# A change to a kernel

A Trainium2 kernel in raw Bass. Each change is traced through the code before it is run; then its result is given, and at the end why.

## The inputs

From the reference program:

~~~python
kernel_name = 'mk_hybrid_d1_jaxref_r8_16f0fa'
~~~

The reference program's inputs, by name, type and shape:

~~~text
L0_attn_a_x: float32 [8, 512, 128]
L0_attn_a_in_proj_w: float32 [512, 128]
L0_attn_a_sel_proj_w: float32 [2072, 128]
L0_attn_a_out_proj_w: float32 [128, 512]
L0_attn_a_A_log: float32 [8]
L0_attn_a_dt_bias: float32 [8]
L0_attn_a_rms_weight: float32 [512]
L0_attn_b_in_proj_w: float32 [384, 128]
L0_attn_b_in_proj_b: float32 [384]
L0_attn_b_out_proj_w: float32 [128, 128]
L0_attn_b_out_proj_b: float32 [128]
L0_ffn_weight: float32 [128, 128]
L0_ffn_alpha: float32 [1]
L0_ffn_bias: float32 [128]
~~~

## The kernel

This version passes the check below. Parts that the changes do not touch are left out, as marked.

~~~python
from contextlib import ExitStack
import numpy as np
import concourse.bass as bass
from concourse import mybir
F32 = mybir.dt.float32
ALU = mybir.AluOpType
ACT = mybir.ActivationFunctionType
AX = mybir.AxisListType
BF16 = mybir.dt.bfloat16
F32R = mybir.dt.float32r
P = 128
NB = 8
# ... lines 13 to 15 left out
HH = 4
# ... lines 17 to 22 left out
BIAS_Q, BIAS_KV, BIAS_F, BIAS_O = 0, 4 * D, 8 * D, 12 * D
BIAS = 16 * D
SC = 48
COS, SIN, BAND, SW, CD = 0, 8, 16, 32, 40
EPS_LN, EPS_RMS = 1e-5, 1e-6
TERNARY = 0.7
TWO_PI = 2.0 * np.pi
ROUND = 1.5 * 2.0 ** 23
WARM_STATS, WARM_NORM, WARM_SCALARS, WARM_ANGLE, WARM_LAST = 4, 1, 4, 2, 2
USES = [[("T", g), ("F", g), ("T", 2 + g), ("KV", 2 * g), ("KV", 2 * g + 1), ("Q", g),
         ("T", 4 + g), ("O", g), ("T", 6 + g), ("F", 2 + g)] for g in range(2)]
VSTEPS = ["stats0", "var0", "stats1", "var1", "max", "sub", "sum", "rec", "onorm", "stats2", "var2"]
GSTEPS = ["ms", "rr"] + [f"{n}{k}" for k in range(3) for n in ("ve", "nm", "rs", "sh")]
XSTEPS = ["x1", "ffn0", "attn", "ffn1"]
# ... lines 37 to 43 stand in the diff
         "red1": 22.05, "Q1": 22.059, "prod2": 22.1, "prod3": 21.3, "red2": 22.55, "red3": 22.575,
         "softmax:0": 22.8, "exp:0": 22.833, "norms:0": 23.8, "prod4": 23.88, "prod5": 23.96, "red4": 24.225,
         "red5": 24.25, "prod6": 24.2, "prod7": 24.3, "tout4": 24.625, "red6": 24.675, "red7": 24.7,
         "onorm:0": 24.85, "prod8": 24.95, "prod9": 24.975, "T4": 25.095, "O0": 25.333, "red8": 25.48,
         "prod10": 25.56, "addO0": 25.76, "var2:0": 26.275, "red9": 26.375, "prod11": 22.9, "xn2:0": 26.5,
         "rs2:0": 26.5, "tout6": 26.542, "red10": 26.6, "red11": 26.625, "softmax:1": 26.75, "T6": 26.824,
         "F2": 27.19, "exp:1": 27.294, "addF2": 27.32, "prod12": 27.6, "prod13": 27.84, "red12": 28.125,
         "red13": 28.15, "norms:1": 28.325, "store:0": 28.458, "prod14": 28.0, "prod15": 28.1,
         "red14": 29.04, "red15": 29.08, "onorm:1": 29.12, "T5": 29.619, "O1": 29.667, "tout5": 29.706,
         "addO1": 30.025, "var2:1": 30.2, "rs2:1": 30.333, "xn2:1": 30.917, "T7": 31.429, "tout7": 31.471,
         "addF3": 31.64, "F3": 31.857, "store:1": 31.941}
ENDING = {f"{n}{m}" for m in range(2 * NB) for n in ("prod", "red")}
ENDING |= {f"{n}:{g}" for g in range(2) for n in ("qcopy", "softmax", "exp", "norms", "onorm", "var2", "rs2", "xn2", "store")}
ENDING |= {f"{n}{t}" for t in range(4, 8) for n in ("T", "tout")}
ENDING |= {f"{n}{w}{g + at}" for g in range(2) for n in ("", "add") for w, at in (("O", 0), ("F", 2))}
def place(pieces, name, emit):
    pieces.append((PLACE[name], emit, name in ENDING))
    pieces.sort(key=lambda piece: piece[0] % UNITS)
def first_chunk(c):
    return isinstance(c, int) and c == 0
def in_ending(c):
    return isinstance(c, int) and c == NC - 1
def at_span(pieces, c, k, low, high, first):
    for at, emit, ends in pieces:
# ... lines 68 to 74 left out
def run_chunks(eng, step, pieces, before_loop=None):
    for k in range(-LEAD, UNITS):
        step(0, k, pieces, first=True)
# ... lines 78 to 92 left out
def g_step(name, c):
    return len(GSTEPS) * c + GSTEPS.index(name) + 1
# ... lines 95 to 105 left out
PA = numbered(["scal_w"] + [n for c in range(NC) for n in (("xn", c, 0), ("T", c, 0), ("T", c, 1))] +
              [("W", 0), ("W", 2), "a", "abs", ("W", 1), "es", "ez", "lz", "alpha", ("W", 3), "w_out", ("W", 4), "dec", "cd", "suf",
               "rows_a", "rows", "mean", "sin", "packed", ("W", 6), ("W", 7)])
PV = numbered(["even", ("bn", 0), ("aggr", 0), ("bn", 1), ("aggr", 1), ("xn", 0, 1), ("bn", 2), ("aggr", 2), ("xn", 1, 1),
               ("bn", 3), ("aggr", 3), ("xn", 2, 1), ("scal", 0, 0), ("scal", 0, 1), ("xn", 3, 1), ("scal", 1, 0), ("scal", 1, 1),
# ... lines 111 to 116 left out
PG = numbered([n for c in range(NC) for n in (("ve", c), ("mean", c), ("rs", c), ("sh", c))] +
              ["rms", "above", "below", "tern"])
TV = numbered([("q", 0), ("q", 1), ("s", 0), ("q", 2), ("s", 1), ("s", 2), ("s", 3), ("max", 0), ("sub", 0), ("q", 4), ("s", 4),
# ... lines 120 to 122 left out
               ("xn", 0), ("xn", 1), ("ao", 2), ("st", 2), ("mv", 2), ("ao", 3), ("st", 3), ("mv", 3),
               ("af", 0), ("af", 1), ("xn", 2), ("xn", 3), ("af", 2), ("af", 3)])
# ... lines 125 to 134 left out
def hybrid_block(nc, x, in_w, sel_w, out_w, a_log, dt_bias, rms_w, qkv_w, qkv_b, ob_w, ob_b, f_w, f_alpha, f_b, out):
    ctx = ExitStack()
    with ctx:
        def sb(name, shape):
            return ctx.enter_context(nc.sbuf_tensor(name, shape, F32))
        def sem(name):
            return ctx.enter_context(nc.semaphore(name))
        def after(eng, s, count):
            if not isinstance(count, int) or count > 0:
                eng.wait_ge(s, count)
# ... lines 145 to 202 left out
        xres = area[:, 3072:4096].rearrange("p (s d) -> p s d", s=NB)
        xn = area[:, 4096:5120].rearrange("p (s d) -> p s d", s=NB)
# ... lines 205 to 214 left out
        eps_ln = sb("eps_ln", [P, NB])
        eps_rms = sb("eps_rms", [P, NB])
        rs_f = sb("rs_f", [P, NB])
        sh_f = sb("sh_f", [P, NB])
# ... lines 219 to 221 left out
        xt = two("xt", P)
        xt_hi_both = ctx.enter_context(nc.sbuf_tensor("xt_hi", [P, 2, P], F32R))
        xt_lo_both = ctx.enter_context(nc.sbuf_tensor("xt_lo", [P, 2, P], F32R))
        xt_hi, xt_lo = [xt_hi_both[:, k] for k in range(2)], [xt_lo_both[:, k] for k in range(2)]
# ... lines 226 to 244 left out
        oraw = sb("oraw", [P, NB, 132])
        q_last = sb("q_last", [P, 2, D])
        w_last = sb("w_last", [P, 3, AH * NB])
        wide = [turned[:, 1024 * k:1024 * k + 1024] for k in range(4)] + [prod[:, 0], prod[:, 1]] + arow
        ps = ctx.enter_context(nc.psum_tensor("ps", [P, 8, 512], F32))
        BK_B, BK_C, BK_T, BK_G, BK_Y, BK_F0, BK_M, BK_F1 = range(8)
        BK_F = (BK_F0, BK_F1)
        ld_x = [sem(f"ld_x{c}") for c in range(NC)]
        ld_scal, ld_sel, ld_w, ld_small = sem("ld_scal"), sem("ld_sel"), sem("ld_w"), sem("ld_small")
        ld_bias, bias_in, bias_split = sem("ld_bias"), sem("bias_in"), sem("bias_split")
# ... lines 255 to 261 stand in the diff
        b_pe, c_pe, u_pe, tb_pe, tc_pe, g_pe = (sem(n) for n in ("b_pe", "c_pe", "u_pe", "tb_pe", "tc_pe", "g_pe"))
        y_pe, s_pe, o_pe = sem("y_pe"), sem("s_pe"), sem("o_pe")
        l_dve, m_dve, yi_dve, y_dve = (sem(n) for n in ("l_dve", "m_dve", "yi_dve", "y_dve"))
        s_dve, q_dve, o_dve = (sem(n) for n in ("s_dve", "q_dve", "o_dve"))
        bs_act, c_act, bT_act, cT_act, u_act, ysq_act = (sem(n) for n in ("bs_act", "c_act", "bT_act", "cT_act", "u_act", "ysq_act"))
        band_pool, bn_pool, cn_pool, wu_pool = sem("band_pool"), sem("bn_pool"), sem("cn_pool"), sem("wu_pool")
        f_red, f_prod, g_prod = sem("f_red"), sem("f_prod"), sem("g_prod")
        fx_in, rows_free, f_pe, f_q, f_T, f_x, f_exp, f_v, f_g, f_n, f_row, f_weights = ([sem(f"{n}{g}") for g in range(2)] for n in (
            "fx_in", "rows_free", "f_pe", "f_q", "f_T", "f_x", "f_exp", "f_v", "f_g", "f_n", "f_row", "f_weights"))
        tv, ta, tp, tg, out_done = (sem(n) for n in ("end_vector", "end_scalar", "end_tensor", "end_gpsimd", "out_done"))
        block = ctx.enter_context(nc.Block())
        def bank(k):
            return ps[:, k, :]
        def half(g):
            return slice(4 * g, 4 * g + 4)
        def pair(p):
            return slice(2 * p, 2 * p + 2)
        bank_of = [7, 3, 0, 2, 7, 4, 7, 3]
        scal_bank = [(3, 4), (5, 6)]
        (Z, AZ, EZ, LZ, RZ, DT, ES, LAM, OM, GAM, DEL, V, NLA, ALPHA, BETA, SPARE, PHI, R1, R2, DEC, SUF, G1, DIF, TMP) = (
# ... lines 282 to 287 stand in the diff
            return a.rearrange("p (j h) -> p j h", h=H)
        @block.sync
        def _(sp):
            sp.dma_start(scal_raw, sel_w[2 * H * N + 3 * H - P:2 * H * N + 3 * H, :]).then_inc(ld_scal, 16)
            for c in range(NC):
                sp.dma_start(x_all[:, NB * c:NB * (c + 1), :], x_rows[c]).then_inc(ld_x[c], 16)
            def spread(v, n):
                return v.unsqueeze(0).broadcast_to([P, n])
            smalls = [(dtb[:], spread(dt_bias, H)), (alog[:], spread(a_log, H)),
                      (alpha_c[:], spread(f_alpha, 1))]
            for dst, src in smalls:
                sp.dma_start(dst, src).then_inc(ld_small, 16)
            with nc.allow_non_contiguous_dma("four columns of weights"):
                sp.dma_start(rms_c[:], rms_w.rearrange("(j p) -> p j", p=P)).then_inc(ld_small, 16)
            sp.dma_start(bias_row[0:3], qkv_b.rearrange("(r d) -> r d", d=D)).then_inc(ld_bias, 16)
            sp.dma_start(bias_row[3:4], f_b.unsqueeze(0)).then_inc(ld_bias, 16)
            sp.dma_start(bias_row[4:5], ob_b.unsqueeze(0)).then_inc(ld_bias, 16)
            for j in range(2):
                sp.dma_start(sel_raw[N // 2 * j:N // 2 * (j + 1)],
                             sel_w[0:2 * H * N, :].rearrange("(r p j) d -> j p r d", j=2, p=N // 2)[j]).then_inc(ld_sel, 16)
            for dst, src in [(in_raw, in_w.rearrange("(r p) d -> p r d", p=P)), (out_raw, out_w),
                             (qkv_raw, qkv_w.rearrange("(r p) d -> p r d", p=P)), (ob_raw, ob_w), (f_raw, f_w)]:
                sp.dma_start(dst, src).then_inc(ld_w, 16)
            def store_turned(c):
                sp.wait_ge(pa, PA["T", c, 1])
                sp.dma_start(xT_rows[NB * c:NB * (c + 1)].rearrange("j d t -> d j t"),
                             xnT[:, NB * c:NB * (c + 1), :]).then_inc(xT_stored if c else xT_first, 16)
            store_turned(0)
            store_turned(1)
            sp.wait_ge(xT_first, 16)
            for b in range(2):
                sp.dma_start(xt[b], xT_rows[b]).then_inc(xt_in[b], 16)
            store_turned(2)
            store_turned(3)
            def spread_bias(k):
                sp.wait_ge(bias_split, 5)
                for at, n, j, row in ((BIAS_Q, 1, 0, 0), (BIAS_KV, 2, 0, 1), (BIAS_KV, 2, 1, 2), (BIAS_F, 1, 0, 3), (BIAS_O, 1, 0, 4)):
                    sp.dma_start(bias3[k:k + 1, at:at + 4 * D].rearrange("o (r n d) -> o r n d", n=n, d=D)[:, :, j],
                                 bias_parts[k][row:row + 1].unsqueeze(1).broadcast_to([1, 4 // n, D])).then_inc(bias_in, 16)
            sp.wait_ge(pa, PA["rows"])
            for k in range(2):
                sp.dma_start(alpha_rows[P * k:P * (k + 1), :], rows_sb[:, 0, k, :]).then_inc(rows_stored, 16)
                sp.dma_start(decay_rows[P * k:P * (k + 1), :], rows_sb[:, 1, k, :]).then_inc(rows_stored, 16)
            def tile_loads(c, b):
# ... lines 332 to 338 stand in the diff
                             .broadcast_to([P, H * P])).then_inc(arow_in[i2], 16)
                after(sp, y_dve, 2 * (tile - 2) + 2)
                if has_state(c, 2 * (b - 2)):
                    after(sp, s_dve, 2 * (tile - 2) + 2)
                if not first_chunk(c) or b == NB - 1:
                    sp.dma_start(sct[i2], packed[:, tile, :]).then_inc(sct_in[i2], 16)
                rows = decay_of_tile[tile]
                for k in range(2):
                    sp.dma_start(drow[i2][64 * k:64 * k + 64].rearrange("p (r t) -> p r t", t=P),
                                 rows[k].unsqueeze(0).broadcast_to([64, 4, P])).then_inc(drow_in[i2], 16)
            sp.wait_ge(xT_stored, 16 * (NC - 1))
            sp.wait_ge(rows_stored, 64)
            for b in range(NB):
                if b == NB - 1:
                    sp.wait_ge(pv, PV["packed"])
                    sp.wait_ge(pa, PA["packed"])
# ... lines 355 to 357 left out
            with sp.Fori(1, NC - 1) as c:
# ... lines 359 to 362 left out
            for p in range(4):
                sp.wait_ge(tv, TV["af", p])
                sp.dma_start(out_rows[NC - 1][:, pair(p)], xres[:, pair(p)]).then_inc(out_done, 16)
            sp.wait_ge(out_done, 64)
        def f_alone(use, c):
            name = use[0] + str(use[1])
            return isinstance(c, int) and c == NC - 1 and PLACE[name] >= UNITS
# ... lines 370 to 392 left out
        def _(pool):
# ... lines 394 to 398 left out
            pool.memset(eps_ln[:], EPS_LN)
# ... lines 400 to 417 left out
            for c in range(NC):
                pool.wait_ge(pv, PV["aggr", c])
                start_tick(pool.tensor_scalar(rstd4[:, c], mv4[:, c, :, 1], 1.0, EPS_LN, ALU.mult, ALU.add), ("ve", c))
# ... lines 421 to 424 left out
                start_tick(pool.tensor_tensor(shift4[:, c], shift4[:, c], rstd4[:, c], ALU.mult), ("sh", c))
# ... lines 426 to 428 left out
            pool.wait_ge(ld_small, 64)
            start_tick(pool.tensor_scalar(rms_c[:], rms_c[:], float(np.sqrt(H * PD)), None, ALU.mult), "rms")
            pool.wait_ge(ld_bias, 48)
            pool.tensor_copy(bias_parts[0], bias_row).then_inc(bias_split, 1)
            pool.wait_ge(bias_split, 1)
            pool.tensor_tensor(bias_mid, bias_row, bias_parts[0], ALU.subtract).then_inc(bias_split, 1)
            pool.wait_ge(bias_split, 2)
            pool.tensor_copy(bias_parts[1], bias_mid).then_inc(bias_split, 1)
            pool.wait_ge(bias_split, 3)
            pool.tensor_tensor(bias_row, bias_mid, bias_parts[1], ALU.subtract).then_inc(bias_split, 1)
# ... lines 439 to 445 stand in the diff
            pool.wait_ge(pg, PG["below"])
            start_tick(pool.tensor_tensor(f_tern, f_abs, f_lo, ALU.subtract), "tern")
            def rotate(dst, by_cos, by_sin):
                out, zc, zs = (a.rearrange("p (h j n) -> p j h n", h=HH, j=2) for a in (dst, by_cos, by_sin))
                pool.tensor_tensor(out[:, 0], zc[:, 0], zs[:, 1], ALU.subtract)
                return pool.tensor_tensor(out[:, 1], zc[:, 1], zs[:, 0], ALU.add)
            def add_b(c, k):
                h, n = k % 2, UNITS * c + k
                pool.wait_ge(bs_act, n + 1)
                after(pool, tb_pe, n - 1)
                if has_state(c, k - 2):
                    after(pool, s_pe, n - 1)
                rotate(bn[h], bc[h], bs[h]).then_inc(bn_pool, 1)
            def band_of(c, k):
                h, i2, n = k % 2, (k // 2) % 2, UNITS * c + k
                if first_chunk(c):
                    pool.wait_ge(pv, PV["band"])
                scalars_ready(pool, c, k)
                after(pool, l_dve, n - 1)
                mask = bandm[:].rearrange("p (a k) -> p a k", k=2).unsqueeze(1).broadcast_to([P, HH, P // 2, 2])
                vals = scalars(c, k)[:, BAND + 2 * HH * h:BAND + 2 * HH * (h + 1)].rearrange("p (h k) -> p h k", k=2)
                pool.tensor_tensor(band[h].rearrange("p (h a k) -> p h a k", h=HH, k=2), mask,
                                  vals.unsqueeze(2).broadcast_to([P, HH, P // 2, 2]), ALU.mult).then_inc(band_pool, 1)
            def add_c(c, k):
                h, n = k % 2, UNITS * c + k
# ... lines 471 to 479 stand in the diff
                after(pool, s_pe, n - 1)
                if first_chunk(c):
                    pool.wait_ge(pv, PV["packed"])
                elif k < 0:
                    scalars_ready(pool, c, k)
                w = scalars(c, k)[:, SW + HH * h:SW + HH * h + HH].unsqueeze(2).broadcast_to([P, HH, PD])
                pool.tensor_tensor(wu[h].rearrange("p (h q) -> p h q", q=PD),
                                   u_nat[i2][:, HH * PD * h:HH * PD * (h + 1)].rearrange("p (h q) -> p h q", q=PD),
                                   w, ALU.mult).then_inc(wu_pool, 1)
            def rms_root(c, g):
                rr = rr_f[:, half(g)]
                pool.wait_ge(o_dve, NB * c + 4 * g + 4)
                pool.tensor_tensor(rr, oraw[:, half(g), D], eps_rms[:, half(g)], ALU.add).then_inc(f_g[g], 1)
                pool.wait_ge(f_g[g], g_step("ms", c))
                pool.tensor_tensor(rr, rr, mhalf[:, half(g)], ALU.pow).then_inc(f_g[g], 1)
            def ln_root(c, k, g):
                rs = rs_f[:, half(g)]
                pool.wait_ge(f_v[g], v_step(f"var{k}", c))
                pool.tensor_tensor(rs, mv_f[:, half(g), 1], eps_ln[:, half(g)], ALU.add).then_inc(f_g[g], 1)
                pool.tensor_scalar(sh_f[:, half(g)], mv_f[:, half(g), 0], -1.0, 0.0, ALU.mult, ALU.add).then_inc(f_g[g], 1)
                pool.wait_ge(f_g[g], g_step(f"ve{k}", c))
# ... lines 501 to 506 stand in the diff
                    pool.wait_ge(f_red, 2 * NB * c + ON_GPSIMD[at - 3] + 1)
                if m % NB < 4:
                    for part in range(2):
                        pool.wait_ge(f_q[part], 2 * c + 2)
                    pool.wait_ge(f_row[g], c + 1)
                    pool.tensor_tensor(by_row(g_ring[at % 3]), query_of(q_row[g]), ks, ALU.mult).then_inc(g_prod, 1)
                else:
                    pool.wait_ge(f_weights[g], c + 1)
                    weights = w_pair[g][:, P * (m % 4 - 2):P * (m % 4 - 1)].rearrange("p (h r) -> p h r", r=NB)
                    pool.tensor_tensor(g_ring[at % 3].rearrange("p (h d r) -> p h d r", r=NB, d=AD),
                                       weights.unsqueeze(2).broadcast_to([P, AH, AD, NB]),
                                       vals.rearrange("p (h d) r -> p h d r", d=AD), ALU.mult).then_inc(g_prod, 1)
            pieces = []
            for m in ON_GPSIMD:
                place(pieces, f"prod{m}", lambda c, m=m: f_product(c, m))
            for g in range(2):
# ... lines 523 to 528 stand in the diff
                    if ok(k - 1) and has_state(c, k - 1):
                        weigh_u(c, k - 1)
                    at_span(pieces, c, k, 0, 0.25, first)
                    if ok(k, 1):
                        add_c(c, k)
                    at_span(pieces, c, k, 0.25, 0.417, first)
                    if ok(k) and has_state(c, k):
                        weigh_u(c, k)
# ... lines 537 to 544 stand in the diff
                else:
                    if ok(k, 1):
                        add_c(c, k)
                    at_span(pieces, c, k, 0, 0.5, first)
                    if ok(k + 1, 1):
                        band_of(c, k + 1)
                    if ok(k + 1, 1):
                        add_b(c, k + 1)
                    at_span(pieces, c, k, 0.5, 1, first)
            add_b(0, 0)
# ... lines 555 to 570 left out
            def root_of(p):
                rs = rs_f[:, pair(p)]
                pool.wait_ge(tv, TV["mv", p])
                tick(pool.tensor_tensor(rs, mv_f[:, pair(p), 1], eps_ln[:, pair(p)], ALU.add), ("ve", p))
# ... lines 575 to 589 left out
        def _(act):
# ... lines 591 to 599 left out
            def x_high(c, b):
                act.wait_ge(xt_in[b % 2], 16 * (NB // 2 * c + b // 2 + 1))
                after(act, c_pe, 2 * (NB * c + b) - 2)
                evac(xt_hi[b % 2], xt[b % 2]).then_inc(xh_act, 1)
# ... lines 604 to 609 left out
            for c in range(NC):
                act.wait_ge(pg, PG["sh", c])
                after(act, pp, PP["T", c - 2, 0] if c >= 2 else 0)
                for b in range(NB // 2):
                    last = act.activation(xn_pro[c % 2][:, b], x_all[:, NB * c + b, :], ACT.Identity,
                                          bias=shift4[:, c, b:b + 1], scale=rstd4[:, c, b:b + 1])
                tick(last, ("xn", c, 0))
# ... lines 617 to 628 left out
            tick(act.activation(tiles(ES), scal[:, :, 8:16], ACT.Exp, scale=-1.0), "es")
            act.wait_ge(pv, PV["az"])
            tick(act.activation(EZ, AZ, ACT.Exp, scale=-1.0), "ez")
            act.wait_ge(pa, PA["ez"])
            tick(act.activation(LZ, EZ, ACT.Ln, bias=1.0), "lz")
# ... lines 634 to 639 left out
            for j in range(4):
                last = act.activation(w_out[:, j], bank(bank_of[5])[:, P * j:P * j + P], ACT.Copy, scale=rms_c[:, j:j + 1])
# ... lines 642 to 651 left out
            act.activation(fsm[:, 1:2], mean, ACT.Copy, scale=TERNARY / (D * D))
            tick(act.activation(fsm[:, 2:3], mean, ACT.Copy, scale=-TERNARY / (D * D)), "mean")
# ... lines 654 to 656 left out
            def u_out(c, k):
                i2, tile = (k // 2) % 2, NB * c + k // 2
                act.wait_ge(u_pe, tile + 1)
                after(act, y_pe, 2 * (tile - 2) + 2)
                if has_state(c, k - 4):
                    after(act, wu_pool, 2 * (tile - 2) + 2)
                evac(u_nat[i2], bank(BK_M)).then_inc(u_act, 1)
            def b_turn(c, k, part):
                h, i2, n = k % 2, (k // 2) % 2, UNITS * c + k
                if part == 0:
# ... lines 667 to 669 left out
                    after(act, bn_pool, n - 1)
                for q in (2 * part, 2 * part + 1):
                    for dst, at in ((bc, COS), (bs, SIN)):
                        last = act.activation(dst[h][:, N * q:N * q + N], bank(BK_B)[:, N * q:N * q + N], ACT.Copy,
                                              scale=scalars(c, k)[:, at + HH * h + q:at + HH * h + q + 1])
                if part == 1:
                    last.then_inc(bs_act, 1)
            def c_turn(c, k, part):
                h, i2, n = k % 2, (k // 2) % 2, UNITS * c + k
                if part == 0:
# ... lines 680 to 682 left out
                    after(act, cn_pool, n - 1)
                for q in (2 * part, 2 * part + 1):
                    for dst, at in ((cc_, COS), (cs, SIN)):
                        last = act.activation(dst[h][:, N * q:N * q + N], bank(BK_C)[:, N * q:N * q + N], ACT.Copy,
                                              scale=scalars(c, k)[:, at + HH * h + q:at + HH * h + q + 1])
                if part == 1:
                    last.then_inc(c_act, 1)
            def bT_out(c, k):
                h, n = k % 2, UNITS * c + k
                act.wait_ge(tb_pe, n + 1)
                after(act, g_pe, n - 1)
                evac(bT[h], bank(BK_T)).then_inc(bT_act, 1)
            def cT_out(c, k):
                h, n = k % 2, UNITS * c + k
                act.wait_ge(tc_pe, n + 1)
                after(act, y_pe, n - 1)
                evac(cT[h], bank(BK_T)).then_inc(cT_act, 1)
            def y_square(c, b):
                tile = NB * c + b
                act.wait_ge(y_dve, 2 * tile + 2)
                after(act, q_dve, tile)
# ... lines 704 to 713 left out
            def f_kv_out(c, q):
                after(act, f_red, 2 * NB * c)
                act.wait_ge(f_pe[q // 2], use_done(("KV", q), c))
                rows = f_bank(("KV", q), c).rearrange("p (s e) -> p s e", s=2)
                if in_ending(c) and q >= 2:
                    if q == 2:
                        act.wait_ge(f_pe[0], use_done(("Q", 0), c))
                        end_tick(evac(q_last[:, 0, :], q_bank(0)[:, 3 * D:4 * D]), ("qc", 0))
                    evac(ks[:, 2 * q:2 * q + 2, :], rows[:, :, 0:D]).then_inc(f_q[1], 1)
                    return
                evac(ks[:, 2 * q:2 * q + 2, :], rows[:, :, 0:D])
                if in_ending(c):
# ... lines 726 to 736 stand in the diff
            def f_softmax_exp(c, g):
                act.wait_ge(f_v[g], v_step("sub", c))
# ... lines 739 to 747 stand in the diff
                place(pieces, f"kvout{q}", lambda c, q=q: f_kv_out(c, q))
            def f_load(c, g):
                act.wait_ge(rows_free[g], 16 * c + 16)
                act.dma_start(xres[:, half(g)], x_rows[c][:, half(g)]).then_inc(fx_in[g], 16)
            def f_store(c, g):
                act.wait_ge(f_x[g], x_step("ffn1", c))
                act.dma_start(out_rows[c][:, half(g)], xres[:, half(g)]).then_inc(rows_free[g], 16)
            for g in range(2):
                place(pieces, f"qcopy:{g}", lambda c, g=g: f_query_row(c, g))
                place(pieces, f"exp:{g}", lambda c, g=g: f_softmax_exp(c, g))
                place(pieces, f"load:{g}", lambda c, g=g: f_load(c, g))
                place(pieces, f"store:{g}", lambda c, g=g: f_store(c, g))
# ... lines 760 to 804 left out
            act.wait_ge(xT_first, 16)
            act.wait_ge(xT_stored, 16 * (NC - 1))
# ... lines 807 to 823 left out
            def exp_of(g):
                act.wait_ge(tv, TV["sub", g])
                end_tick(act.activation(q_bank(g), att[:, 4 * P * g:4 * P * (g + 1)], ACT.Exp, scale=float(AD) ** -0.5), ("e", g))
# ... lines 827 to 840 left out
        def _(dve):
# ... lines 842 to 852 left out
            tick(dve.tensor_reduce(even[:], ident[:].rearrange("p (a k) -> p k a", k=2), AX.X, ALU.add), "even")
# ... lines 854 to 861 left out
            def normalised(c):
                dve.wait_ge(pg, PG["sh", c])
                after(dve, pp, PP["T", c - 2, 1] if c >= 2 else 0)
                for b in range(NB // 2, NB):
                    last = dve.tensor_scalar(xn_pro[c % 2][:, b], x_all[:, NB * c + b, :],
                                             mv4[:, c, b, 0:1], rstd4[:, c, b:b + 1], ALU.subtract, ALU.mult)
                tick(last, ("xn", c, 1))
# ... lines 869 to 873 left out
            def low_part(g):
                dve.wait_ge(pa, PA["W", g])
                hi, lo = (w_sel_hi[:, 512 * g:512 * g + 512], w_sel_lo[:, 512 * g:512 * g + 512]) if g < 4 else (w_in_hi[:], w_in_lo[:])
                tick(dve.tensor_tensor(lo, bank(bank_of[g]), hi.bitcast(F32), ALU.subtract), ("lo", g))
# ... lines 878 to 897 left out
            tick(dve.tensor_tensor(tiles(Z), scal[:, :, 0:8], per_head, ALU.add), None, True)
# ... lines 899 to 901 left out
            tick(dve.tensor_scalar(TMP, ES, 1.0, None, ALU.add), None, True)
# ... lines 903 to 905 left out
            tick(dve.tensor_tensor(DT, RZ, LZ, ALU.add), "dt", True)
# ... lines 907 to 910 left out
            tick(dve.tensor_scalar(OM, LAM, -1.0, 1.0, ALU.mult, ALU.add))
# ... lines 912 to 914 left out
            tick(dve.tensor_scalar(R1, bank(0)[:, 0:NT * H], 1.0 / TWO_PI, ROUND, ALU.mult, ALU.add), None, True)
            tick(dve.tensor_scalar(R1, R1, -ROUND, None, ALU.add), None, True)
            tick(dve.scalar_tensor_tensor(PHI, R1, -c1, bank(0)[:, 0:NT * H], ALU.mult, ALU.add), "phi_read", True)
            tick(dve.scalar_tensor_tensor(R2, R1, -c2, PHI, ALU.mult, ALU.add), None, True)
            tick(dve.scalar_tensor_tensor(PHI, R1, -c3, R2, ALU.mult, ALU.add), None, True)
# ... lines 920 to 922 left out
            tick(dve.tensor_scalar(R2, R2, -1.0, float(np.pi / 2), ALU.mult, ALU.add), "red")
# ... lines 924 to 928 left out
            dve.wait_ge(pp, PP["shifts"])
            tick(dve.tensor_copy(TMP, bank(5)[:, NT * H:2 * NT * H]), None, True)
            tick(dve.tensor_tensor(DIF, GAM, TMP, ALU.subtract), None, True)
            pairs = packed[:, :, BAND:BAND + 2 * H].rearrange("p j (h k) -> p j h k", k=2)
            for k in range(2):
                tick(dve.scalar_tensor_tensor(pairs[:, :, :, k], tiles(DIF), even[:, k:k + 1], tiles(TMP), ALU.mult, ALU.add),
                     "band" if k == 1 else None)
            low_part(4)
            tick(dve.tensor_tensor(G1, GAM, bank(5)[:, 0:NT * H], ALU.add), None, True)
            dve.wait_ge(pa, PA["suf"])
# ... lines 939 to 944 stand in the diff
                dve.wait_ge(band_pool, n + 1)
                after(dve, m_dve, n - 1)
                dve.tensor_tensor_scan(lmat[h], arow[i2][:, HH * P * h:HH * P * (h + 1)], band[h], 0.0,
                                       ALU.mult, ALU.add).then_inc(l_dve, 1)
            def weigh_scores(c, k):
                h, n = k % 2, UNITS * c + k
                dve.wait_ge(g_pe, n + 1)
                dve.wait_ge(l_dve, n + 1)
                after(dve, y_pe, n - 1)
                dve.tensor_tensor(mmat[h], bank(BK_G), lmat[h], ALU.mult).then_inc(m_dve, 1)
            def y_of(c, k, inter):
# ... lines 956 to 958 left out
                after(dve, o_pe, tile - 1)
                dst = yT[i2][:, 2 * P * h:2 * P * (h + 1)]
                if inter:
# ... lines 962 to 965 left out
                    dve.tensor_tensor(dst, bank(BK_Y)[:, 0:2 * P], yinter[:], ALU.add).then_inc(y_dve, 1)
                else:
                    dve.tensor_copy(dst, bank(BK_Y)[:, 0:2 * P]).then_inc(y_dve, 1)
            def state_of(c, k):
# ... lines 970 to 979 left out
                for q in range(HH):
                    last = dve.scalar_tensor_tensor(st[:, q], st[:, q], scalars(c, k)[:, CD + HH * h + q:CD + HH * h + q + 1], own[:, q],
                                                    ALU.mult, ALU.add)
                last.then_inc(s_dve, 1)
            def y_sum(c, b):
                tile = NB * c + b
                dve.wait_ge(ysq_act, tile + 1)
                after(dve, o_pe, tile)
                dve.tensor_reduce(ysum[:], ysq[:].rearrange("p (t j) -> p t j", j=4), AX.X, ALU.add).then_inc(q_dve, 1)
# ... lines 989 to 991 left out
            def f_x1(c, g):
                dve.wait_ge(f_g[g], g_step("rr", c))
                dve.wait_ge(fx_in[g], 16 * c + 16)
                for q in range(4 * g, 4 * g + 4):
                    last = dve.scalar_tensor_tensor(xres[:, q], oraw[:, q, 0:D], rr_f[:, q:q + 1], xres[:, q], ALU.mult, ALU.add)
                last.then_inc(f_x[g], 1)
            def f_var(c, k, g):
                dve.wait_ge(f_x[g], x_step(XSTEPS[k], c))
                for s in range(4 * g, 4 * g + 4):
                    last = dve.bn_stats(stats_f[:, s], xres[:, s])
# ... lines 1002 to 1007 left out
            def f_add(c, what):
                g = what[1] % 2
                dve.wait_ge(f_pe[g], use_done(what, c))
                rows = xres[:, half(g), :].rearrange("p j d -> p (j d)")
                dve.tensor_tensor(rows, f_bank(what, c), rows, ALU.add).then_inc(f_x[g], 1)
# ... lines 1013 to 1027 left out
            def f_reduce(c, m):
# ... lines 1029 to 1035 left out
                if m % NB < 4:
                    dve.tensor_reduce(att_s[:, s].rearrange("p h r -> p r h"), src.rearrange("p (r h d) -> p r h d", r=NB, d=AD),
                                      AX.X, ALU.add).then_inc(f_red, 1)
                else:
                    dve.tensor_reduce(xn[:, s, :], src.rearrange("p (e r) -> p e r", r=NB), AX.X, ALU.add).then_inc(f_red, 1)
            def f_softmax(c, g):
# ... lines 1042 to 1045 left out
                dve.tensor_tensor(rows, rows, amax[:, half(g)].unsqueeze(3).broadcast_to([P, 4, AH, NB]), ALU.subtract).then_inc(f_v[g], 1)
            def f_norms(c, g):
                dve.wait_ge(f_exp[g], c + 1)
                dve.tensor_reduce(asum[:, half(g)], q_bank(g).rearrange("p (s h r) -> p s h r", s=4, r=NB), AX.X, ALU.add).then_inc(f_v[g], 1)
# ... lines 1050 to 1055 left out
            def f_onorm(c, g):
# ... lines 1057 to 1059 left out
                rows = xn[:, two_tiles].rearrange("p s (h d) -> p (s h) d", d=AD)
# ... lines 1061 to 1063 left out
            for g in range(2):
                place(pieces, f"x1:{g}", lambda c, g=g: f_x1(c, g))
                for k in range(3):
                    place(pieces, f"var{k}:{g}", lambda c, k=k, g=g: f_var(c, k, g))
                place(pieces, f"softmax:{g}", lambda c, g=g: f_softmax(c, g))
                place(pieces, f"norms:{g}", lambda c, g=g: f_norms(c, g))
                place(pieces, f"onorm:{g}", lambda c, g=g: f_onorm(c, g))
            for what in (("F", 0), ("F", 1), ("O", 0), ("O", 1), ("F", 2), ("F", 3)):
                place(pieces, f"add{what[0]}{what[1]}", lambda c, what=what: f_add(c, what))
            for m in ON_VECTOR:
                place(pieces, f"prod{m}", lambda c, m=m: f_product(c, m))
            for m in range(2 * NB):
                place(pieces, f"red{m}", lambda c, m=m: f_reduce(c, m))
            def step(c, k, pieces, first=False, last=False):
                ok = present(first, last)
                if k % 2 == 0:
                    at_span(pieces, c, k, 0, 0.075, first)
# ... lines 1081 to 1086 stand in the diff
                    at_span(pieces, c, k, 0.65, 0.775, first)
                    if ok(k - 1):
                        y_of(c, k - 1, not first or k - 1 >= FIRST_INTER)
                    at_span(pieces, c, k, 0.775, 0.9, first)
                    if ok(k):
                        weigh_scores(c, k)
                    at_span(pieces, c, k, 0.9, 1, first)
                else:
                    at_span(pieces, c, k, 0, 0.16, first)
                    if ok(k, 1):
                        scan(c, k)
# ... lines 1098 to 1121 left out
            def sum_scores(s):
# ... lines 1123 to 1126 left out
                end_tick(dve.tensor_reduce(att_s[:, s].rearrange("p h r -> p r h"), wide[s].rearrange("p (r h d) -> p r h d", r=NB, d=AD),
                                           AX.X, ALU.add), ("s", s))
            def shift_of(g):
# ... lines 1130 to 1133 left out
                end_tick(dve.tensor_tensor(rows, rows, amax[:, half(g)].unsqueeze(3).broadcast_to([P, 4, AH, NB]), ALU.subtract), ("sub", g))
# ... lines 1135 to 1138 left out
            def weights(g):
                dve.wait_ge(ta, TA["e", g])
                end_tick(dve.tensor_reduce(asum[:, half(g)], q_bank(g).rearrange("p (s h r) -> p s h r", s=4, r=NB), AX.X, ALU.add), ("sum", g))
# ... lines 1142 to 1156 left out
            def fold(s, n, before, name):
                dve.wait_ge(tv, TV[before, s])
                end_tick(dve.tensor_tensor(wide[s][:, 0:n], wide[s][:, 0:n], wide[s][:, n:2 * n], ALU.add), (name, s))
            def add_to_x(p, src, of, name):
                dve.wait_ge(tp, TP[of, p])
                rows = xres[:, pair(p), :].rearrange("p j d -> p (j d)")
                end_tick(dve.tensor_tensor(rows, src[:, 0:2 * D], rows, ALU.add), (name, p))
            def attended(p):
                add_to_x(p, o_bank[p], "O", "ao")
                dve.wait_ge(tv, TV["ao", p])
                for s in range(2 * p, 2 * p + 2):
                    last = dve.bn_stats(stats_f[:, s], xres[:, s])
# ... lines 1169 to 1174 left out
            def norm_of(p):
                dve.wait_ge(tg, TG["rs", p])
                for s in range(2 * p, 2 * p + 2):
                    last = dve.tensor_scalar(xn[:, s], xres[:, s], mv_f[:, s, 0:1], rs_f[:, s:s + 1], ALU.subtract, ALU.mult)
                end_tick(last, ("xn", p))
# ... lines 1180 to 1224 left out
        def _(pe):
# ... lines 1226 to 1243 left out
            pe.wait_ge(pg, PG["sh", 0])
# ... lines 1245 to 1251 left out
            for c in range(NC):
                for g in range(2):
                    pe.wait_ge(pv if g else pa, (PV if g else PA)["xn", c, g])
                    after(pe, pa, PA["T", c - 1, g] if c else 0)
# ... lines 1256 to 1260 left out
                for g in range(2):
                    pe.wait_ge(pa, PA["T", c, g])
                    after(pe, pv, PV["scal", c - 2, g] if c >= 2 else 0)
                    for q in range(4):
                        last = pe.matmul(bank(scal_bank[c % 2][g])[:, P * q:P * q + P], xnT[:, NB * c + 4 * g + q, :], w_scal[:],
                                         start=True, stop=True)
                    tick(last, ("scal", c, g))
            def three_passes(i2, out, hi, lo, signal):
                pe.matmul(out, xt_hi[i2], hi, start=True, stop=False)
                pe.matmul(out, xt_hi[i2], lo, start=False, stop=False)
# ... lines 1271 to 1289 stand in the diff
            pe.wait_ge(pv, PV["scal", 2, 0])
            turn_weights(1)
            turn_weights(3)
            pe.wait_ge(ld_w, 80)
            pe.wait_ge(pv, PV["scal", 2, 1])
            turn_weights(5)
            pe.wait_ge(pv, PV["lo", 0])
            turn_weights(4)
            pe.wait_ge(consts, 3)
            pe.wait_ge(pv, PV["az"])
            keep_warm(WARM_SCALARS, 5)
# ... lines 1301 to 1332 left out
            def turn_b(c, k):
                h, n = k % 2, UNITS * c + k
                pe.wait_ge(bn_pool, n + 1)
                after(pe, cT_act, n)
# ... lines 1337 to 1342 left out
            def scores(c, k):
# ... lines 1344 to 1346 left out
                after(pe, m_dve, n)
                if has_state(c, k - 1):
                    after(pe, s_dve, n)
# ... lines 1350 to 1353 left out
            def outputs(c, k, inter):
# ... lines 1355 to 1358 left out
                after(pe, y_dve, n)
# ... lines 1360 to 1363 left out
                if inter:
                    after(pe, s_dve, n - UNITS + 1)
# ... lines 1366 to 1370 left out
            def states(c, k):
                h, n = k % 2, UNITS * c + k
                pe.wait_ge(wu_pool, n + 1)
                after(pe, m_dve, n + 1)
# ... lines 1375 to 1400 left out
            def f_turn(c, t):
                g, norm = t % 2, ["xn0", "xn1", "onorm", "xn2"][t // 2]
# ... lines 1403 to 1409 left out
                else:
                    pe.wait_ge(f_n[g], 3 * c + int(norm[2]) + 1)
                turn(BK_F[g], [xn[:, 4 * g + q, :] for q in range(4)]).then_inc(f_pe[g], 1)
# ... lines 1413 to 1441 left out
            for what, q in USES[0] + USES[1]:
                if what == "T":
                    place(pieces, f"T{q}", lambda c, q=q: f_turn(c, q))
                elif what == "KV":
                    place(pieces, f"KV{q}", lambda c, q=q: f_kv(c, q))
                elif what == "Q":
                    place(pieces, f"Q{q}", lambda c, q=q: f_query(c, q))
                else:
                    place(pieces, f"{what}{q}", lambda c, what=what, q=q: f_project(c, (what, q)))
# ... lines 1451 to 1531 left out
            def turn_pair(p):
                pe.wait_ge(tv, TV["xn", p])
                end_tick(turn_to(acc_bank[p], p), ("t", p))
            def turn_to(dst, p):
                for s in range(2):
                    last = pe.transpose(dst[:, 2 * P + P * s:2 * P + P * s + P], xn[:, 2 * p + s, :], ident[:])
# ... lines 1538 to 1582 left out
~~~

## The check

Each version is built for the chip and then run in the instruction-level simulator with its race detector on. The run must end, and the outputs must be finite and agree with the reference within bounds. A version can fail by a data race, a semaphore race, a deadlock, NaN or inf, wrong values, a read of memory that it has not written, or a refusal by the build. The simulator fills memory that was never written with NaN and refuses most reads of bytes that still belong to an earlier tile.

## Change 1, to the kernel above

~~~diff
--- before.py
+++ after.py
@@ -37,7 +37,7 @@
 PLACE = {"qcopy:1": 22.2, "qcopy:0": 20.6, "rr:0": 10.583, "load:0": 12.708, "x1:0": 14.425, "var0:0": 14.875, "rs0:0": 15.333, "xn0:0": 15.647,
          "tout0": 15.824, "T0": 15.952, "F0": 16.176, "addF0": 16.5, "var1:0": 16.525, "rs1:0": 16.667,
          "load:1": 17.353, "rr:1": 17.833, "xn1:0": 18.083, "x1:1": 18.3, "T2": 18.588, "tout2": 18.667,
-         "var0:1": 18.725, "xn0:1": 18.75, "rs0:1": 18.833, "tout1": 19.176, "kvout0": 19.235, "KV0": 19.286,
+         "var0:1": 18.725, "xn0:1": 18.9, "rs0:1": 18.833, "tout1": 19.176, "kvout0": 19.235, "KV0": 19.286,
          "T1": 19.524, "addF1": 19.68, "var1:1": 19.72, "F1": 19.762, "KV1": 19.81, "kvout1": 20.042,
          "rs1:1": 20.167, "xn1:1": 20.208, "tout3": 20.292, "Q0": 20.353, "kvout2": 20.417, "T3": 20.471,
          "kvout3": 20.875, "KV2": 20.882, "KV3": 21.048, "prod0": 21.24, "prod1": 21.28, "red0": 21.44,
@@ -255,7 +255,7 @@
         consts = sem("consts")
         pv, pg, pa, pp = sem("pro_vector"), sem("pro_gpsimd"), sem("pro_scalar"), sem("pro_tensor")
         rows_stored = sem("rows_stored")
-        xT_first, xT_stored, xh_act, xl_pool = sem("xT_first"), sem("xT_stored"), sem("xh_act"), sem("xl_pool")
+        xT_first, xT_stored, xh_act, xl_dve = sem("xT_first"), sem("xT_stored"), sem("xh_act"), sem("xl_dve")
         packed_done = sem("packed_done")
         xt_in, sct_in = [sem("xt_in0"), sem("xt_in1")], [sem("sct_in0"), sem("sct_in1")]
         arow_in, drow_in = [sem("arow_in0"), sem("arow_in1")], [sem("drow_in0"), sem("drow_in1")]
@@ -282,6 +282,7 @@
             small[:, k, :] for k in range(24))
         g_area = small[:].rearrange("p a b -> p (a b)")
         g_ring = [g_area[:, 1024 * k:1024 * k + 1024] for k in range(3)]
+        g_carrier = g_area[:, 3840:3841]
         q_row = [g_area[:, 3072 + D * g:3072 + D * (g + 1)] for g in range(2)]
         w_pair = [g_area[:, 3328 + 2 * P * g:3328 + 2 * P * (g + 1)] for g in range(2)]
         def tiles(a):
@@ -332,7 +333,7 @@
                 i2 = b % 2
                 tile = NB * c + b
                 if not (first_chunk(c) and b < 2):
-                    after(sp, xl_pool, tile - 1)
+                    after(sp, xl_dve, tile - 1)
                     sp.dma_start(xt[i2], xT_rows[tile]).then_inc(xt_in[i2], 16)
                 after(sp, l_dve, 2 * (tile - 2) + 2)
                 sp.dma_start(arow[i2], alpha_of_tile[tile].unsqueeze(0)
@@ -439,7 +440,7 @@
             pool.wait_ge(bias_split, 4)
             pool.tensor_copy(bias_parts[2], bias_row).then_inc(bias_split, 1)
             pool.wait_ge(xh_act, 1)
-            pool.tensor_tensor(xt_lo[0], xt[0], xt_hi[0].bitcast(F32), ALU.subtract).then_inc(xl_pool, 1)
+            pool.tensor_tensor(xt_lo[0], xt[0], xt_hi[0].bitcast(F32), ALU.subtract).then_inc(xl_dve, 1)
             pool.wait_ge(pa, PA["mean"])
             start_tick(pool.tensor_scalar(f_abs, f_raw, fsm[:, 1:2], alpha_c[:, 0:1], ALU.is_gt, ALU.mult), "above")
             start_tick(pool.tensor_scalar(f_lo, f_raw, fsm[:, 2:3], alpha_c[:, 0:1], ALU.is_lt, ALU.mult), "below")
@@ -471,9 +472,6 @@
                 pool.wait_ge(c_act, n + 1)
                 after(pool, tc_pe, n - 1)
                 rotate(cn[h], cc_[h], cs[h]).then_inc(cn_pool, 1)
-            def x_low(c, b):
-                pool.wait_ge(xh_act, NB * c + b + 1)
-                pool.tensor_tensor(xt_lo[b % 2], xt[b % 2], xt_hi[b % 2].bitcast(F32), ALU.subtract).then_inc(xl_pool, 1)
             def weigh_u(c, k):
                 h, i2, n = k % 2, (k // 2) % 2, UNITS * c + k
                 pool.wait_ge(u_act, NB * c + k // 2 + 1)
@@ -501,6 +499,12 @@
                 pool.tensor_tensor(rs, rs, mhalf[:, half(g)], ALU.pow).then_inc(f_g[g], 1)
                 pool.wait_ge(f_g[g], g_step(f"rs{k}", c))
                 pool.tensor_tensor(sh_f[:, half(g)], sh_f[:, half(g)], rs, ALU.mult).then_inc(f_g[g], 1)
+            def f_norm(c, k, g):
+                pool.wait_ge(f_g[g], g_step(f"sh{k}", c))
+                pool.tensor_tensor(g_carrier, eps_ln[:, 0:1], eps_ln[:, 0:1], ALU.add)
+                for s in range(4 * g, 4 * g + 4):
+                    last = pool.tensor_scalar(xn[:, s], xres[:, s], rs_f[:, s:s + 1], sh_f[:, s:s + 1], ALU.mult, ALU.add)
+                last.then_inc(f_n[g], 1)
             def f_product(c, m):
                 g, at = m // NB, ON_GPSIMD.index(m)
                 if at >= 3:
@@ -523,6 +527,7 @@
                 place(pieces, f"rr:{g}", lambda c, g=g: rms_root(c, g))
                 for k in range(3):
                     place(pieces, f"rs{k}:{g}", lambda c, k=k, g=g: ln_root(c, k, g))
+                    place(pieces, f"xn{k}:{g}", lambda c, k=k, g=g: f_norm(c, k, g))
             def step(c, k, pieces, first=False, last=False):
                 ok = present(first, last)
                 if k % 2 == 0:
@@ -537,8 +542,6 @@
                     at_span(pieces, c, k, 0.417, 0.75, first)
                     if ok(k + 1, 1):
                         add_b(c, k + 1)
-                    if ok(k + 2, 1):
-                        x_low(c, (k + 2) // 2)
                     at_span(pieces, c, k, 0.75, 0.917, first)
                     if ok(k + 1, 1):
                         band_of(c, k + 1)
@@ -726,11 +729,6 @@
                     evac(vals_last[:, 2 * q:2 * q + 2, :], rows[:, :, D:2 * D]).then_inc(f_q[0], 1)
                     return
                 evac(vals[:, :, 2 * q:2 * q + 2].rearrange("p e s -> p s e"), rows[:, :, D:2 * D]).then_inc(f_q[q // 2], 1)
-            def f_norm(c, k, g):
-                act.wait_ge(f_g[g], g_step(f"sh{k}", c))
-                for s in range(4 * g, 4 * g + 4):
-                    last = act.activation(xn[:, s], xres[:, s], ACT.Identity, bias=sh_f[:, s:s + 1], scale=rs_f[:, s:s + 1])
-                last.then_inc(f_n[g], 1)
             def f_query_row(c, g):
                 act.wait_ge(f_pe[g], use_done(("Q", g), c))
                 evac(q_row[g], q_bank(g)[:, 3 * D:4 * D]).then_inc(f_row[g], 1)
@@ -739,9 +737,6 @@
                 rows = att[:, 4 * P * g:4 * P * (g + 1)]
                 act.activation(q_bank(g), rows, ACT.Exp, scale=float(AD) ** -0.5).then_inc(f_exp[g], 1)
             pieces = []
-            for g in range(2):
-                for k in range(3):
-                    place(pieces, f"xn{k}:{g}", lambda c, k=k, g=g: f_norm(c, k, g))
             for t in range(8):
                 place(pieces, f"tout{t}", lambda c, t=t: f_T_out(c, t))
             for q in range(NB // 2):
@@ -939,6 +934,9 @@
             tick(dve.tensor_tensor(packed[:, :, SW:SW + H], tiles(G1), tiles(SUF), ALU.mult), "packed")
             for g in range(2):
                 dve.wait_ge(rows_free[g], 16)
+            def x_low(c, b):
+                dve.wait_ge(xh_act, NB * c + b + 1)
+                dve.tensor_tensor(xt_lo[b % 2], xt[b % 2], xt_hi[b % 2].bitcast(F32), ALU.subtract).then_inc(xl_dve, 1)
             def scan(c, k):
                 h, i2, n = k % 2, (k // 2) % 2, UNITS * c + k
                 dve.wait_ge(arow_in[i2], 16 * (NB // 2 * c + k // 4 + 1))
@@ -1081,6 +1079,8 @@
                     if ok(k - 1):
                         weigh_scores(c, k - 1)
                     at_span(pieces, c, k, 0.075, 0.175, first)
+                    if ok(k + 2, 1):
+                        x_low(c, (k + 2) // 2)
                     at_span(pieces, c, k, 0.175, 0.65, first)
                     if ok(k - 1) and has_state(c, k - 1):
                         state_of(c, k - 1)
@@ -1271,19 +1271,19 @@
                 pe.matmul(out, xt_lo[i2], hi, start=False, stop=True).then_inc(signal, 1)
             def project_u(c, k):
                 tile = NB * c + k // 2
-                pe.wait_ge(xl_pool, tile + 1)
+                pe.wait_ge(xl_dve, tile + 1)
                 after(pe, u_act, tile)
                 after(pe, o_dve, tile - 2)
                 three_passes((k // 2) % 2, bank(BK_M), w_in_hi[:], w_in_lo[:], u_pe)
             def project_b(c, k):
                 h, i2, n = k % 2, (k // 2) % 2, UNITS * c + k
-                pe.wait_ge(xl_pool, NB * c + k // 2 + 1)
+                pe.wait_ge(xl_dve, NB * c + k // 2 + 1)
                 after(pe, bs_act, n)
                 at = HH * N * h
                 three_passes(i2, bank(BK_B), w_sel_hi[:, at:at + HH * N], w_sel_lo[:, at:at + HH * N], b_pe)
             def project_c(c, k):
                 h, i2, n = k % 2, (k // 2) % 2, UNITS * c + k
-                pe.wait_ge(xl_pool, NB * c + k // 2 + 1)
+                pe.wait_ge(xl_dve, NB * c + k // 2 + 1)
                 after(pe, c_act, n)
                 at = HH * N * (2 + h)
                 three_passes(i2, bank(BK_C), w_sel_hi[:, at:at + HH * N], w_sel_lo[:, at:at + HH * N], c_pe)
~~~

### Trace

1. Hunks in order.
 - `PLACE`: `xn0:1` moves from 18.75 to 18.9.
 - Semaphore `xl_pool` becomes `xl_dve`.
 - New `g_carrier = g_area[:, 3840:3841]`, in `small`.
 - `tile_loads` waits on `xl_dve`.
 - The GpSimd prologue subtraction for tile 0 increments `xl_dve`.
 - `x_low` leaves GpSimd.
 - `f_norm` appears on GpSimd with a `g_carrier` write; it touches `xn`, `xres`, `rs_f`, `sh_f`, `f_n`.
 - Its pieces are placed on GpSimd, and the `x_low` call in the GpSimd step goes.
 - ScalarE loses `f_norm` and its pieces.
 - VectorE gains `x_low` and calls it after position 0.175 of even steps.
 - The three PE projections wait on `xl_dve`.

2. Placement. `place` sorts by `piece[0] % UNITS`. With NB = 8 there are two units per tile, so UNITS = 16. `f_norm` waits `f_g[g]` at `sh{k}`, raised only by `ln_root` on the same queue, so each `xn` must follow its `rs` in issue order. Pairs: 15.333/15.647, 16.667/18.083, 18.833/18.9, 20.167/20.208, 30.333/30.917. All are increasing, and none wraps past a multiple of 16 between its members. The old 18.75 would have stood before 18.833 on the same queue and blocked for ever; 18.9 removes that. `rs2:0` and `xn2:0` are both 26.5. The loop places `rs` first and Python's sort is stable, so `rs2:0` is emitted first. Closed.

3. Space and bounds of `g_carrier`. `bank(5)[:, NT * H:2 * NT * H]` fits one bank of 512 fp32, so NT*H is at most 256. Four `store_turned` calls give NC = 4, hence NT = 32, and H = 8 from `scal[:, :, 0:8]`. `small` then has 24*256 = 6144 columns. `g_ring` covers 0..3071, `q_row` 3072..3327, `w_pair` 3328..3839. Column 3840 is the first of slot 15. Counting Z, AZ, EZ, LZ, RZ, DT, ES, LAM, OM, GAM, DEL, V, NLA, ALPHA, BETA makes slot 15 `SPARE`. No printed line uses `SPARE`, and nothing is allocated. Its input `eps_ln[:, 0:1]` is written by `pool.memset(eps_ln[:], EPS_LN)` on the same engine long before.

4. Are repeated `g_carrier` writes a write-write race? Between two of them stands at least one wait on GpSimd's own later completion: the next `f_norm` waits for an `sh` raised by an instruction issued after the earlier carrier. The same 16 partitions also stay with the same core, as the Trainium skill's GPSIMD page states. No reader exists. Closed.

5. Operands of the new `tensor_scalar`: `xn[:, s]`, `xres[:, s]` and two `[P, 1]` fp32 scalars, all in SBUF. GpSimd touches no PSUM here. The formula `x * rs + sh` equals the removed `ACT.Identity` with `scale=rs`, `bias=sh`. `sh_f` is -mean times rs. The values match up to rounding.

6. Reads in `f_norm`. `rs_f` and `sh_f`: the wait for `sh{k}` covers `rs{k}` too, since GSTEPS lists `rs` before `sh` and `ln_root` waits on `rs` before issuing `sh`. `xres`: `ln_root` waits `f_v` at `var{k}`, and `f_var` waits `f_x`, so the latest add has completed. The next write to `xres` is `f_add`, which waits `f_pe` of the projection fed by the turn. The turn waits `f_n[g] >= 3c + k + 1`, raised by the last of the four operations. Four `xn` rows are written with one increment on the last; each core processes its share in order and completion joins all eight. Closed.

7. Writes to `xn`. Does something read the old `xn` that ScalarE order used to protect? For k = 1 at c = 0, the reader is turn T0; `var1` needs `addF0`, which needs F0, after T0 on the PE. For k = 0 at c = 1, the readers were T6/T7; `x1` is behind `addF2`/`addF3` on VectorE, which waited for F2/F3. For k = 2, `addO` follows O, which follows T4/T5. In the very first chunk `xn` lies in `area`, used by the prologue. ScalarE has `act.wait_ge(xT_stored, 16 * (NC - 1))`. GpSimd reaches `f_norm` only through `f_x1`, which waits `fx_in[g] >= 16`, raised by a load from the ScalarE queue's pieces. The link survives, given that the pieces run after ScalarE's waits on `pp` for the turned weights; the `xT_stored` wait concerns `xnT`, not `area`.

8. `rs_f`/`sh_f` reuse: the next `ln_root` for the same g waits for `var{k+1}`, which descends from the turn that needed `f_n`. The previous reads are over.

9. `x_low` on VectorE. Tile t writes `xt_lo[t % 2]`, last read by the PE for tile t-2. `x_high` waits `c_pe >= 2t - 2`, the projection of unit 2t-3, and `x_low` waits `xh_act >= t + 1`. `xt` is reloaded for tile t after `xl_dve >= t - 1`, meaning tile t-2 was subtracted. Both inputs and the output start at partition 0, so the two-input quadrant hazard does not arise. Closed.

10. Counts: GpSimd gives `xl_dve` 1 for tile 0, VectorE gives t+1 for tile t. Two engines now raise one semaphore. Could VectorE's increment for tile 1 meet `pe.wait_ge(xl_dve, 1)` before tile 0's subtraction? VectorE calls `x_low(0, 1)` in step k = 0. The printed lines do not show that the wait `xh_act >= 2` alone orders it after GpSimd. `scan` waits `band_pool >= 1` from GpSimd's later `band_of`, and `add_b(0, 0)` waits `bs_act`, fed by a projection that itself needed `xl_dve >= 1`. Whether `scan(0, 0)` is issued before step 0 stands in left-out lines. Odd steps call `scan` under `ok(k, 1)`, and GpSimd's explicit `add_b(0, 0)` shows unit 0 peeled ahead of the steps. This makes the order likely, not proved.

11. Deadlock check, tile t at step k = 2t-2. Loading `xt` for t comes after all of `tile_loads` for t-1, which needs `l_dve`, `y_dve` and `s_dve` at 2t-4, units up to 2t-5. Step 2t-4 issued `state_of` and `y_of` for 2t-5. For `x_high`, `c_pe >= 2t - 2` means unit 2t-3, whose scores were already consumed by `weigh_scores(k-1)` at the start of this step. Middle trip t = 4, k = 6: limits 4, 4, 4 and c_pe 6, all met. The last tile of a chunk looks ahead by `ok(k + 2, 1)`, as the moved call did. The remaining link is what ScalarE issues before `x_high`, such as `y_square` needing `y_of(k-1)` at 0.775; those lines are left out.

12. Weighing. The removed ScalarE and GpSimd blocks leave no consumer without a signal, and the one placement that would have hung was moved. The riskiest new access is `xn` written by GpSimd, closed by `pool.wait_ge(f_g[g], g_step(f"sh{k}", c))` with its chain through `f_v` and `f_x`. The open risks are the shared `xl_dve` start (semaphore race) and ScalarE order before `x_high` (hang). Neither is shown by printed lines. The forecast is a pass.

Verdict before the run: it passes the check (chance of passing: 77 in 100).

### Result

The version deadlocked.

~~~text
DeadlockException: Deadlock detected!
simulate(): machine quiescent with 16 timeline(s) still parked — deadlock:
  Core 0: PE waits for PL, PL waits for PE.
  The program has branches, so an instruction said to be still to come may never run.
  Core 0: PE is stuck at I-7676 (Matmult, kernel.py:1234): f_n1 (Sem178) is 2 and must be >= 3. PL I-994 (TensorScalarPtr, kernel.py:506) adds 1 on each pass of its loop, and PL is stuck in that loop at I-1333; 5 more instructions would add to it.
  Core 0: PL is stuck at I-1333 (TensorTensor, kernel.py:451): s_pe (Sem137) is 30 and must be >= 31. PE I-6675 (Matmult, kernel.py:1377) adds 1 on each pass of its loop, and PE is stuck in that 
~~~

## Trying a fix

PE waits for `f_n1` at 3, which is `T7` of chunk 0: `3 * c + int(norm[2]) + 1` with c = 0 and `xn2`. The count is 2, from `xn0:1` and `xn1:1`. GpSimd has passed that point: `s_pe` at 31 is n - 1 in `add_b` for unit 32, issued at the end of step 15 of chunk 1. The change moved the `xn` pieces to GpSimd, whose even step issues pieces only below 0.917. `"xn2:1": 30.917` falls at 0.917 of even step 14, and the step ends after `band_of`, so it is never issued. The repair must put it in a span GpSimd has, after `rs2:1` at 30.333 and before `T7`; 30.9 does so without a new span. The other five `xn` places all fall inside spans. The message is cut in the PE part.

~~~diff
--- before.py
+++ after.py
@@ -51,5 +51,5 @@
          "red13": 28.15, "norms:1": 28.325, "store:0": 28.458, "prod14": 28.0, "prod15": 28.1,
          "red14": 29.04, "red15": 29.08, "onorm:1": 29.12, "T5": 29.619, "O1": 29.667, "tout5": 29.706,
-         "addO1": 30.025, "var2:1": 30.2, "rs2:1": 30.333, "xn2:1": 30.917, "T7": 31.429, "tout7": 31.471,
+         "addO1": 30.025, "var2:1": 30.2, "rs2:1": 30.333, "xn2:1": 30.9, "T7": 31.429, "tout7": 31.471,
          "addF3": 31.64, "F3": 31.857, "store:1": 31.941}
 ENDING = {f"{n}{m}" for m in range(2 * NB) for n in ("prod", "red")}
~~~

At 30.9 the piece falls in GpSimd's span from 0.75 to 0.917, as 18.9 does, so `f_n1` reaches 3 before `add_b` for unit 32. The piece waits only for `sh2`, raised after `rs2:1` earlier in the same queue, so it brings no new cycle. No space or count changes. Left over are faults that the hang hid, such as a race in the ending. A pass is likely. Chance of passing: 83 in 100.

The patched version passed the check.

The run confirms that moving `xn2:1` alone cures the fault and that the hang hid no race or ending fault that the check finds; the patched version was not run on a chip. It gives up no part of the change. `at_span(pieces, c, k, 0.917, 1, first)` after `band_of` would also mend the gap, untried. Two wordings need correcting: `add_b(c, k + 1)` stands before the odd step's last span, and `sh2` is raised inside the `rs2:1` piece.

## Why change 1 failed

A piece is emitted only by an `at_span` whose range holds its place. The comparison inside `at_span` is left out, but the two runs show that GpSimd's span from 0.75 to 0.917 does not take 30.917: no other piece on that queue stands between 30.9 and 30.917, so had that span emitted the old place too, the patch would have changed nothing. Before the change ScalarE's queue emitted this place, through spans in left-out lines. A chip would likely hang too, since the increment is absent from the program (not run).

The trace in hindsight. Step 2 went wrong. It checked `30.333/30.917` for order and closed, without asking whether a GpSimd span contains 14.917 after `piece[0] % UNITS`. The printed even step stops at 0.917, while the odd step runs on to 1. Setting the six places against those bounds leaves only 30.917 at the edge.

Step 6 took the `f_n` increment as issued. Step 12's statement that no consumer is left without a signal is false. So is its statement that the one placement that would have hung was moved.

Step 11 looked for a hang at `x_high`; the message names no such wait. Step 10's semaphore race on `xl_dve` is not borne out: the patched version keeps both incrementing engines and passed the check, which settles nothing about a chip.

To carry over. When scheduled pieces move to another engine's queue, check each place against that engine's own emission spans, boundaries included, as well as its order among neighbours; a place in a gap drops the instruction and its semaphore increment.
